# A change to a kernel

A Trainium2 kernel in Tile. Each change is traced through the code before it is run; then its result is given, and at the end why.

## The inputs

The reference program's inputs, by name, type and shape:

~~~text
x: float32 [16, 96, 64, 64]
L0_conv_fc1_w: float32 [96, 96]
L0_conv_fc1_b: float32 [96]
L0_conv_fc1_s: float32 [96]
L0_conv_fc1_t: float32 [96]
L0_conv_ew: float32 [192, 192]
L0_conv_eb: float32 [192]
L0_conv_es: float32 [192]
L0_conv_et: float32 [192]
L0_conv_fc2_w: float32 [96, 192]
L0_conv_fc2_b: float32 [96]
L0_conv_fc2_s: float32 [96]
L0_conv_fc2_t: float32 [96]
L1_conv_ln_g: float32 [2, 96]
L1_conv_ln_b: float32 [2, 96]
L1_conv_in_w: float32 [2, 96, 384]
L1_conv_conv_w: float32 [2, 192, 4]
L1_conv_conv_b: float32 [2, 192]
L1_conv_xproj_w: float32 [2, 192, 38]
L1_conv_dt_w: float32 [2, 6, 192]
L1_conv_dt_b: float32 [2, 192]
L1_conv_A_log: float32 [2, 192, 16]
L1_conv_Dp: float32 [2, 192]
L1_conv_out_w: float32 [2, 192, 96]
L1_conv_gp_w: float32 [96, 96]
L1_conv_gp_b: float32 [96]
L1_conv_fus_w: float32 [96, 192]
L1_conv_fus_b: float32 [96]
L1_conv_bn_g: float32 [96]
L1_conv_bn_b: float32 [96]
~~~

## The kernel

This version passes the check below. Parts that the changes do not touch are left out, as marked.

~~~python
from collections import deque
from contextlib import ExitStack
from functools import partial
import concourse.bass as bass
import concourse.tile as tile
from concourse import mybir
from concourse.masks import make_identity
from concourse._compat import with_exitstack
F32 = mybir.dt.float32
U16 = mybir.dt.uint16
BF16 = mybir.dt.bfloat16
AF = mybir.ActivationFunctionType
ALU = mybir.AluOpType
AX = mybir.AxisListType
PSUM = bass.MemoryType.PSUM
DRAM = bass.MemoryType.DRAM
@with_exitstack
def tile_conv_knn_mamba(ctx: ExitStack, tc: tile.TileContext, w: dict, out: bass.AP):
    nc = tc.nc
    x = w["x"]
    NB, C, H, W = x.shape
    L = H * W
    WS = 8
    NN = WS * WS
    K = 9
    KO = K - 1
    NQ = H // WS
    NW = W // WS
    NP = NW // 2
    Q = 512
    QH = Q // 2
    QJ = Q // 128
    O = w["L0_conv_ew"].shape[1]
    NS = w["L1_conv_A_log"].shape[2]
    R = w["L1_conv_dt_w"].shape[1]
    D = w["L1_conv_dt_w"].shape[2]
    NL = w["L1_conv_ln_g"].shape[0]
    NT = w["L1_conv_conv_w"].shape[1]
    HALO = NT - 1
    CB = 64
    NB3 = D // CB
    NPR = NS // 2
    EPS = 1e-5
    assert C == 96 and O == 2 * C and D == 2 * C and WS * W == Q and D == 128 + CB and NN == CB
    const = ctx.enter_context(tc.tile_pool(name="const", bufs=1))
    dram1 = ctx.enter_context(tc.tile_pool(name="dram1", bufs=1, space=DRAM))
    dram = ctx.enter_context(tc.tile_pool(name="dram", bufs=3, space=DRAM))
    ident = const.tile([128, 128], F32, name="ident")
    make_identity(nc, ident)
    cmat = const.tile([C, C], F32, name="cmat")
    nc.vector.tensor_scalar(cmat, ident[:C, :C], -1.0 / C, None, ALU.add)
    node = const.tile([NN, 1], F32, name="node")
    nc.gpsimd.iota(node, pattern=[[0, 1]], base=0, channel_multiplier=1, allow_small_or_imprecise_dtypes=True)
    minus_node = const.tile([NN, 1], F32, name="minus_node")
    nc.vector.tensor_scalar(minus_node, node, -1.0, None, ALU.mult)
    neg1 = const.tile([128, 1], F32, name="neg1")
    nc.vector.memset(neg1, -1.0)
    eps_t = const.tile([128, 1], F32, name="eps_t")
    nc.vector.memset(eps_t, EPS)
    NOH = 2
    ohs = []
    for i in range(NOH):
        oh = const.tile([128, 2, NN, KO], F32, name=f"oh{i}")
# ... lines 64 to 68 left out
    NHS = 2
    own = const.tile([NN + 1, NN], F32, name="own")
# ... lines 71 to 73 left out
    for i in range(NHS):
        hs = const.tile([NN + 1, NW, NN], F32, name=f"hs{i}")
        nc.vector.tensor_scalar(hs[:NN], ident[:NN, :NN].unsqueeze(1).to_broadcast([NN, NW, NN]), -1e30, None, ALU.mult)
        hss.append(hs)
    def load(name, shape, src):
        t = const.tile(shape, F32, name=name)
        nc.sync.dma_start(out=t, in_=src)
        return t
    def column(name, key, n=1):
        src = w[key].rearrange("(n p o) -> p n o", n=n, o=1)
        return load(name, [C, n, 1], src)
    def compact(name, src):
        t = const.tile([128, 2], F32, name=name)
        src = src.rearrange("(p o) -> p o", o=1)
        nc.scalar.dma_start(out=t[:, 0:1], in_=src[:128])
        for h in range(2):
            nc.scalar.dma_start(out=t[h * CB : (h + 1) * CB, 1:2], in_=src[128:])
        return t
    def rows(name, src, n, pool=const):
        t = pool.tile([128, 3, n], F32, name=name)
        nc.vector.memset(t, 0.0)
        nc.scalar.dma_start(out=t[:, 0, :], in_=src[:128])
        for h in range(2):
            nc.scalar.dma_start(out=t[h * CB : (h + 1) * CB, 1 + h, :], in_=src[128:])
        return t
# ... lines 99 to 102 left out
    fc2T = rows("fc2T", w["L0_conv_fc2_w"], C)
    fc2_b, fc2_s, fc2_t = (column(f"fc2_{k}", f"L0_conv_fc2_{k}") for k in "bst")
    with tc.tile_pool(name="scales", bufs=1) as sp:
        srow = sp.tile([128, C], F32, name="fc2_srow")
# ... lines 107 to 111 left out
    ewd = const.tile([C, O], F32, name="ewd")
# ... lines 113 to 116 left out
    fold = const.tile([128, CB], F32, name="fold")
    nc.vector.tensor_tensor(fold, dup[:, 0], dup[:, 1], ALU.add)
    DT0 = 2 * NS
    PARTS = (0, 64, 96)
    ONE0 = PARTS[2] + NS
    bsel = const.tile([128, NPR, 128], BF16, name="bsel")
# ... lines 123 to 128 left out
    ones_cc = const.tile([C, C], F32, name="ones_cc")
    nc.vector.memset(ones_cc, 1.0)
    mhalf = const.tile([128, QJ], F32, name="mhalf")
    nc.vector.memset(mhalf, -0.5)
    NDA = 4
    das = [const.tile([128, NB3, Q], F32, name=f"da{i}") for i in range(NDA)]
    zeros = const.tile([128, NB3], F32, name="zeros")
    nc.vector.memset(zeros, 0.0)
    NHN = 2
    hns = []
    for i in range(NHN):
        t = const.tile([128, HALO + Q], F32, name=f"hn{i}")
        nc.vector.memset(t, 1.0)
        hns.append(t)
    dbl = const.tile([128, Q], F32, name="dbl")
    nc.vector.memset(dbl, 1.0)
    bparts = []
    for i in range(2):
        t = const.tile([128, Q], BF16, name=f"bparts{i}")
        nc.vector.memset(t, 0.0)
        bparts.append(t)
    conv_in, z_in, conv_b, xproj, dt_w, a_neg, dp_diag, out_w = ([] for _ in range(8))
    with tc.tile_pool(name="setup", bufs=2) as sp, tc.tile_pool(name="setup_ps", bufs=2, space=PSUM) as spp:
        for i in range(NL):
            iw = sp.tile([C, 2 * D], F32, tag="iw", name=f"in_w{i}")
            nc.scalar.dma_start(out=iw, in_=w["L1_conv_in_w"][i])
            g = sp.tile([C, 1], F32, tag="g", name=f"g{i}")
            nc.scalar.dma_start(out=g, in_=w["L1_conv_ln_g"][i].rearrange("(p o) -> p o", o=1))
            lb = sp.tile([C, C + 1], F32, tag="lb", name=f"lb{i}")
            nc.vector.memset(lb, 0.0)
            nc.scalar.dma_start(out=lb[:, C : C + 1], in_=w["L1_conv_ln_b"][i].rearrange("(p o) -> p o", o=1))
            gw = sp.tile([C, 2 * D], F32, tag="gw", name=f"gw{i}")
            nc.vector.tensor_scalar(gw, iw, g, None, ALU.mult)
            cm = sp.tile([C, C + 1], F32, tag="cm", name=f"cm{i}")
            nc.vector.memset(cm, 0.0)
            nc.vector.tensor_copy(cm[:, :C], cmat)
            pb = spp.tile([C + 1, 2 * D], F32, tag="pb", name=f"pb{i}")
            nc.tensor.matmul(pb, lhsT=cm, rhs=gw, start=True, stop=False)
            nc.tensor.matmul(pb, lhsT=lb, rhs=iw, start=False, stop=True)
            wz = const.tile([128, D], F32, name=f"z_in{i}")
            nc.vector.memset(wz, 0.0)
            nc.vector.tensor_copy(wz[: C + 1], pb[:, D:])
            z_in.append(wz)
            cw = sp.tile([C + 1, NT, D], F32, tag="cw", name=f"cw{i}")
            nc.scalar.dma_start(
                out=cw.rearrange("p k d -> p (k d)"),
                in_=w["L1_conv_conv_w"][i].rearrange("k d -> (k d)").unsqueeze(0).to_broadcast([C + 1, NT * D]),
            )
            wc = const.tile([128, NT, D], F32, name=f"conv_in{i}")
            nc.vector.memset(wc, 0.0)
            nc.vector.tensor_tensor(wc[: C + 1], cw, pb[:, :D].unsqueeze(1).to_broadcast([C + 1, NT, D]), ALU.mult)
            conv_in.append(wc)
            conv_b.append(compact(f"conv_b{i}", w["L1_conv_conv_b"][i]))
            xr = rows(f"xr{i}", w["L1_conv_xproj_w"][i], R + 2 * NS, sp)
            xp = const.tile([128, 3, ONE0], F32, name=f"xproj{i}")
            nc.vector.memset(xp, 0.0)
            for r, src, n in ((0, R, 2 * NS), (DT0, 0, R), (PARTS[1], R, NS), (PARTS[2], R, NS)):
                nc.vector.tensor_copy(xp[:, :, r : r + n], xr[:, :, src : src + n])
            xproj.append(xp)
            out_w.append(rows(f"out_w{i}", w["L1_conv_out_w"][i], C))
            dw = const.tile([128, D], F32, name=f"dt_w{i}")
            nc.vector.memset(dw, 0.0)
            nc.scalar.dma_start(out=dw[DT0 : DT0 + R], in_=w["L1_conv_dt_w"][i])
            nc.scalar.dma_start(out=dw[ONE0 : ONE0 + 1], in_=w["L1_conv_dt_b"][i].rearrange("(o d) -> o d", o=1))
            dt_w.append(dw)
            an = const.tile([128, NB3, NPR], F32, name=f"a{i}")
            for k in range(NB3):
                for h in range(2):
                    nc.scalar.dma_start(
                        out=an[h * CB : (h + 1) * CB, k, :],
                        in_=w["L1_conv_A_log"][i].rearrange("(k c) (n h) -> h k c n", c=CB, h=2)[h, k],
                    )
            nc.scalar.activation(an, an, AF.Exp)
            nc.vector.tensor_scalar(an, an, -1.0, None, ALU.mult)
            a_neg.append(an)
            dp = compact(f"dp{i}", w["L1_conv_Dp"][i])
            dd = const.tile([128, 2, 128], F32, name=f"dp_diag{i}")
            for j in range(2):
                nc.vector.tensor_scalar(dd[:, j, :], ident, dp[:, j : j + 1], None, ALU.mult)
            dp_diag.append(dd)
    gpT = load("gpT", [C, C], w["L1_conv_gp_w"])
    gp_b = column("gp_b", "L1_conv_gp_b")
    fusT = load("fusT", [C, 2, C], w["L1_conv_fus_w"].rearrange("(j p) o -> p j o", p=C))
    fus_b = column("fus_b", "L1_conv_fus_b")
    bn_g = column("bn_g", "L1_conv_bn_g")
    bn_b = column("bn_b", "L1_conv_bn_b")
    stats = const.tile([C, NB * NQ, nc.vector.BN_STATS_DIM], F32, name="stats")
    x1_d = [dram1.tile([C, L], F32, name=f"x1_d{b}") for b in range(NB)]
    o_d = [dram1.tile([C, L], F32, name=f"o_d{b}") for b in range(NB)]
    main = ExitStack()
    pr = main.enter_context(tc.tile_pool(name="ring", bufs=2))
    pb = main.enter_context(tc.tile_pool(name="ps_b", bufs=1, space=PSUM))
    pd = main.enter_context(tc.tile_pool(name="ps_d", bufs=1, space=PSUM))
    py = main.enter_context(tc.tile_pool(name="ps_y", bufs=1, space=PSUM))
    pm = main.enter_context(tc.tile_pool(name="ps_m", bufs=2, space=PSUM))
    seqs = {}
    between = deque()
    later = [[], []]
    late = []
    free = deque(range(NDA))
    unset = set(range(NDA))
    TABLE = object()
    means = {}
    gcs = {}
    NSEQ = 13
    def half(h):
        return slice(h * CB, (h + 1) * CB)
    closing, opening, uses = [], [], []
    def apart(products, use):
        closing.append((products, use))
    def close_steps():
        while closing:
            products, use = closing.pop(0)
            uses.append(partial(use, products()))
    def open_steps():
        for several in (uses, opening):
            while several:
                several.pop(0)()
    nodes_of = {}
    chosen_of = {}
    def nearest(b, q):
        nm = f"{b}_{q}"
        xr = pr.tile([C, Q], F32, tag="seq", name=f"x_{nm}", bufs=NSEQ)
# ... lines 252 to 255 left out
        pf = pm.tile([C, Q], F32, tag="mm", name=f"pf_{nm}")
        nc.tensor.matmul(pf, lhsT=fc1T, rhs=xr, start=True, stop=True)
        y = pr.tile([C, Q], F32, tag="y0", name=f"y_{nm}")
# ... lines 259 to 267 left out
        sq = pr.tile([C, Q], F32, tag="sq", name=f"sq_{nm}")
        nc.gpsimd.tensor_tensor(sq, y, y, ALU.mult)
        yield
        ss = pm.tile([C, Q], F32, tag="mm", name=f"ss_{nm}")
        nc.tensor.matmul(ss, lhsT=ones_cc, rhs=sq, start=True, stop=True)
        nc.scalar.copy(sq[0:1], ss[0:1])
        ss_d = dram.tile([1, Q], F32, tag="ss_d", name=f"ssd_{nm}")
        nc.sync.dma_start(out=ss_d, in_=sq[0:1])
        r4 = pr.tile([128, 2, QJ], F32, tag="r4", name=f"r4_{nm}")
# ... lines 277 to 284 left out
        r4_d = dram.tile([2, Q], F32, tag="r4_d", name=f"r4d_{nm}")
        nc.sync.dma_start(out=r4_d.rearrange("t (p j) -> p t j", j=QJ), in_=r4[:, 0:2])
        rn = pr.tile([C, Q], F32, tag="rs", name=f"rn_{nm}")
# ... lines 288 to 292 left out
        xn = pr.tile([C, Q], F32, tag="xn", name=f"xn_{nm}", bufs=1)
        nc.gpsimd.tensor_tensor(xn, y, rn, ALU.mult)
        yield
        sc = pm.tile([128, NP, NN], F32, tag="mm", name=f"sc_{nm}")
# ... lines 297 to 302 left out
        scs = pr.tile([128, NP, NN], F32, tag="scs", name=f"scs_{nm}", bufs=1)
        nc.scalar.copy(scs, sc)
        yield
        idx = pr.tile([128, NP, KO], U16, tag="idx", name=f"idx_{nm}")
        for p in range(NP):
            m1 = pr.tile([128, KO], F32, tag="m1", name=f"m1_{nm}_{p}")
            nc.vector.max(m1, scs[:, p, :])
            opening.append(partial(nc.vector.max_index, idx[:, p, :], m1, scs[:, p, :]))
            yield
        idx_d = dram.tile([NP, 128, KO], U16, tag="idx_d", name=f"idxd_{nm}")
        nc.sync.dma_start(out=idx_d.rearrange("p i k -> i p k"), in_=idx)
        chosen_of[b, q] = idx_d
    def most(out, g, at):
        nc.vector.tensor_reduce(out, g, AX.X, ALU.max)
        if at is not None:
            free.append(at)
    def edges(b, q):
        nm = f"{b}_{q}"
        y = nodes_of.pop((b, q))
        idx_d = chosen_of.pop((b, q))
        for hf in range(2):
            idb = pr.tile([NN, NP, NN * KO], U16, tag="idb", name=f"idb_{nm}_{hf}", bufs=1)
# ... lines 325 to 339 left out
            for p in range(2):
                pv = pm.tile([128, 2, O], F32, tag="mm", name=f"pv_{nm}_{hf}_{p}")
# ... lines 342 to 345 left out
                vu = pr.tile([128, 2, O], F32, tag="vu", name=f"vu_{nm}_{hf}_{p}")
# ... lines 347 to 349 left out
            if hf == 0:
                hqa = pr.tile([128, Q], F32, tag="hqa", name=f"hqa_{nm}", bufs=1)
                hqb = pr.tile([128, QH], F32, tag="hqb", name=f"hqb_{nm}", bufs=1)
                hqa4 = hqa.rearrange("p (r w c) -> p w r c", r=WS, w=NW)
                hqb4 = hqb.rearrange("p (r w c) -> p w r c", r=WS, w=NP)
            for p in range(2):
                ohw = [ohs[p][:, h].rearrange("j i k -> j (i k)") for h in range(2)]
                at = free.popleft()
                g3 = das[at]
                unset.add(at)
                for part in range(3):
                    t = pm.tile([128, Q], F32, tag="mm", name=f"t_{nm}_{hf}_{p}_{part}")
# ... lines 362 to 372 left out
                    later[1].append(
                        partial(
                            most,
                            hqb4[:, w2] if part == 2 else hqa4[:, 2 * w2 + part],
# ... lines 377 to 382 left out
            if hf == 1:
                t = pm.tile([128, Q], F32, tag="mm", name=f"ta_{nm}")
                nc.tensor.matmul(t, lhsT=ew1[:, :128], rhs=y, start=True, stop=True)
                sa = pr.tile([128, Q], F32, tag="sa", name=f"sa_{nm}", bufs=1)
# ... lines 387 to 393 left out
                t = pm.tile([128, QH], F32, tag="mm", name=f"tb_{nm}")
# ... lines 395 to 397 left out
                sb = pr.tile([128, QH], F32, tag="sb", name=f"sb_{nm}", bufs=1)
# ... lines 399 to 406 left out
            yield
            yield
        late.append(partial(nc.vector.tensor_tensor, hqa, hqa, sa, ALU.max))
        late.append(partial(nc.vector.tensor_tensor, hqb, hqb, sb, ALU.max))
        yield
        yield
        xr = seqs[b, q]
        def product():
            pf = pm.tile([C, Q], F32, tag="mm", name=f"pf2_{nm}")
            nc.tensor.matmul(pf, lhsT=fc2T[:, 0, :], rhs=hqa, start=True, stop=False)
            pf4 = pf.rearrange("o (r p h c) -> o h r p c", r=WS, h=2, c=WS)
            for h in range(2):
                nc.tensor.matmul(
                    pf4[:, h],
                    lhsT=fc2T[:, 1 + h, :],
                    rhs=hqb.rearrange("k (r p c) -> k r p c", r=WS, c=WS),
                    start=False,
                    stop=False,
                )
            nc.tensor.matmul(pf, lhsT=ident[:C, :C], rhs=xr, start=False, stop=True)
            return pf
        made2 = []
        apart(product, made2.append)
        yield
        if q == 0:
            means[b] = pr.tile([C, NQ], F32, tag="mean", name=f"mean_{b}")
# ... lines 433 to 436 left out
        yield
    def pooled(b):
        mean = pr.tile([C, 1], F32, tag="mean1", name=f"mean1_{b}")
        nc.vector.reduce_sum(mean, means.pop(b), AX.X)
        yield
        pg = pm.tile([C, 1], F32, tag="mm", name=f"pg_{b}")
        nc.tensor.matmul(pg, lhsT=gpT, rhs=mean, start=True, stop=True)
        yield
        gp = pr.tile([C, 1], F32, tag="gp", name=f"gp_{b}")
        nc.scalar.activation(gp, pg, AF.Relu, bias=gp_b[:, 0, :], scale=1.0 / L)
        yield
        gc = pr.tile([C, 1], F32, tag="gc", name=f"gc_{b}")
        def product():
            ps = pm.tile([C, 1], F32, tag="mm", name=f"pg2_{b}")
            nc.tensor.matmul(ps, lhsT=fusT[:, 1, :], rhs=gp, start=True, stop=True)
            return ps
        apart(product, lambda ps: nc.scalar.activation(gc, ps, AF.Identity, bias=fus_b[:, 0, :]))
        yield
        gcs[b] = gc
    items = [(b, i, k) for b in range(NB) for i in range(NL) for k in range(NQ)]
    NI = len(items)
    made = {}
    carried = {}
    def norm(n):
        b, i, k = items[n]
        nm = f"{b}_{i}_{k}"
        seq = seqs[b, k]
        hn = hns[n % NHN]
        if k == 0:
            nc.gpsimd.memset(hn[:, :HALO], 0.0)
        else:
            nc.gpsimd.tensor_copy(hn[:, :HALO], hns[(n - 1) % NHN][:, Q:])
        pc = pm.tile([C, Q], F32, tag="mm", name=f"pc_{nm}")
        nc.tensor.matmul(pc, lhsT=cmat, rhs=seq, start=True, stop=True)
        sq = pr.tile([C, Q], F32, tag="sq", name=f"sqv_{nm}")
        nc.scalar.activation(sq, pc, AF.Square)
        yield
        ps = pm.tile([C, Q], F32, tag="mm", name=f"pvar_{nm}")
        nc.tensor.matmul(ps, lhsT=ones_cc, rhs=sq, start=True, stop=True)
        rs = pr.tile([C, Q], F32, tag="rs", name=f"rs_{nm}")
        nc.scalar.activation(rs, ps, AF.Ln, bias=eps_t[:C], scale=1.0 / C)
        nc.scalar.activation(rs, rs, AF.Exp, scale=-0.5)
        yield
        nc.gpsimd.tensor_tensor(hn[:C, HALO:], seq, rs, ALU.mult)
    def prelude(n):
        b, i, k = items[n]
        nm = f"{b}_{i}_{k}"
        hn = hns[n % NHN]
        xc = pr.tile([128, Q + QH], F32, tag="xc", name=f"xc_{nm}")
        z = pr.tile([128, Q + QH], F32, tag="z", name=f"z_{nm}", bufs=4)
        def project(wt, taps, part, out, bias):
            ps = pm.tile([128, QH if part else Q], F32, tag="mm", name=f"pj{part}_{nm}_{taps}")
# ... lines 489 to 507 left out
        for part in range(2):
# ... lines 509 to 512 left out
        ps = pm.tile([ONE0, Q], F32, tag="mm", name=f"pd_{nm}")
# ... lines 514 to 521 left out
        c_d = dram.tile([NS, Q], F32, tag="c_d", name=f"cd_{nm}")
        nc.sync.dma_start(out=c_d, in_=dbl[NS : 2 * NS, :])
        e = pr.tile([128, Q + QH], F32, tag="e", name=f"e_{nm}", bufs=1)
        rl = pr.tile([128, Q + QH], F32, tag="rl", name=f"rl_{nm}", bufs=1)
        va = pm.tile([128, Q], F32, tag="mm", name=f"pdta_{nm}")
        nc.tensor.matmul(va, lhsT=dt_w[i][:, :128], rhs=dbl, start=True, stop=True)
        vb = pm.tile([128, QH], F32, tag="mm", name=f"pdtb_{nm}")
# ... lines 529 to 532 left out
        for v, cols in ((va, slice(0, Q)), (vb, slice(Q, Q + QH))):
# ... lines 534 to 536 left out
        nc.scalar.activation(e, e, AF.Exp, scale=-1.0)
        s1 = pr.tile([128, Q + QH], F32, tag="s1", name=f"s1_{nm}", bufs=1)
        nc.scalar.activation(s1, e, AF.Identity, bias=1.0)
        yield
        ln = pr.tile([128, Q + QH], F32, tag="ln", name=f"ln_{nm}", bufs=1)
        nc.scalar.activation(ln, s1, AF.Ln)
        nc.scalar.activation(s1, s1, AF.Identity, bias=neg1)
# ... lines 544 to 552 left out
        delta = pr.tile([128, NB3, Q], F32, tag="delta", name=f"delta_{nm}")
        doubled(delta, ln)
        u = pr.tile([128, NB3, Q], F32, tag="u", name=f"u_{nm}")
        nc.gpsimd.tensor_tensor(s1, ln, xc, ALU.mult)
        made[n] = (xc, z, bp, c_d, delta, u)
        yield
        doubled(u, s1)
        nc.gpsimd.tensor_tensor(bp[PARTS[2] : ONE0], dbl[PARTS[2] : ONE0], bp[PARTS[2] : ONE0], ALU.subtract)
    def doubled(t, src):
        for h in range(2):
            for k in range(2):
                nc.sync.dma_start(out=t[half(h), k, :], in_=src[half(k), :Q])
            for k in range(2):
                nc.sync.dma_start(out=t[half(h), 2, bass.ts(k, QH)], in_=src[half(k), Q:])
    def chosen(n, p):
        b, i, k = items[n]
        nm = f"{b}_{i}_{k}_{p}"
        _, _, _, c_d, delta, _ = made[n]
        ct = pr.tile([128, Q], F32, tag="ct", name=f"ct_{nm}", bufs=4)
        for h in range(2):
            nc.sync.dma_start(out=ct[half(h)], in_=c_d[2 * p + h : 2 * p + h + 1, :].to_broadcast([CB, Q]))
        at = free.popleft()
        da = das[at]
        if at in unset:
# ... lines 577 to 581 left out
    def carry(n):
        _, i, _ = items[n]
        first = pr.tile([128, NB3, NPR], F32, tag="first", name=f"first_{n}")
# ... lines 585 to 590 left out
        for part in range(2):
# ... lines 592 to 595 left out
    def bcast(n, p):
        bt = pb.tile([128, Q], F32, tag="bt", name=f"bt_{n}_{p}")
        nc.tensor.matmul(bt, lhsT=bsel[:, p, :], rhs=made[n][2], start=True, stop=True)
        return bt
    def times_b(n, p, bt):
        db = pd.tile([128, NB3, Q], F32, tag="db", name=f"db_{n}_{p}")
        nc.vector.tensor_tensor(db, made[n][5], bt.unsqueeze(1).to_broadcast([128, NB3, Q]), ALU.mult)
        return db
    def folded(n, p, hb, y):
        i = items[n][1]
        xc = made[n][0]
        if p == 0:
            nc.tensor.matmul(y[0], lhsT=dp_diag[i][:, 0, :], rhs=xc[:, :Q], start=True, stop=False)
            nc.tensor.matmul(y[1], lhsT=dp_diag[i][:, 1, :], rhs=xc[:, Q:], start=True, stop=False)
        for h in range(2):
            nc.tensor.matmul(y[0][half(h)], lhsT=fold, rhs=hb[:, h, :], start=False, stop=(p == NPR - 1))
        for h in range(2):
            nc.tensor.matmul(
                y[1][half(h)], lhsT=fold, rhs=hb[:, 2, bass.ts(h, QH)], start=False, stop=(p == NPR - 1)
            )
    def gates(n, y):
        z = made[n][1]
        return [
            partial(nc.vector.tensor_tensor, z[:, cols], z[:, cols], part, ALU.mult)
            for cols, part in zip((slice(0, Q), slice(Q, Q + QH)), y)
        ]
    def tail(n):
        b, i, k = items[n]
        nm = f"{b}_{i}_{k}"
        seq = seqs[b, k]
        z = made[n][1]
        def product():
            po = pm.tile([C, Q], F32, tag="mm", name=f"pow_{nm}")
            nc.tensor.matmul(po, lhsT=out_w[i][:, 0, :], rhs=z[:, :Q], start=True, stop=False)
            for h in range(2):
                nc.tensor.matmul(
                    po[:, bass.ts(h, QH)], lhsT=out_w[i][:, 1 + h, :], rhs=z[:, Q:], start=False, stop=False
                )
            nc.tensor.matmul(po, lhsT=ident[:C, :C], rhs=seq, start=False, stop=True)
            return po
        apart(product, lambda po: nc.scalar.copy(seq, po))
        del made[n]
        if i == NL - 1:
            yield
            yield
            po = pm.tile([C, Q], F32, tag="mm", name=f"po_{nm}")
            nc.tensor.matmul(po, lhsT=fusT[:, 0, :], rhs=seq, start=True, stop=True)
            o = pr.tile([C, Q], F32, tag="xn", name=f"o_{nm}", bufs=1)
            nc.scalar.activation(o, po, AF.Identity, bias=gcs[b])
            yield
            yield
            nc.vector.bn_stats(stats[:, b * NQ + k, :], o)
            nc.sync.dma_start(out=o_d[b][:, bass.ts(k, Q)], in_=o)
    def drain(*several):
        several = list(several)
        while several:
            open_steps()
            several = [g for g in several if next(g, several) is not several]
            close_steps()
            for rest in (*later, late):
                while rest:
                    rest.pop(0)()
        open_steps()
    main.enter_context(tc.manual_schedule())
    drain(nearest(0, 0))
    for q in range(NQ):
        drain(*([nearest(0, q + 1)] if q + 1 < NQ else []), *([edges(0, q)] if q < NQ - 2 else []))
    for n in range(2):
        drain(norm(n))
        drain(prelude(n))
    AHEAD = 2
    order = [(n, p) for n in range(NI) for p in range(NPR)]
    coming = deque(order)
    soon = {}
    def ahead():
        if coming:
            t = coming.popleft()
            soon[t] = chosen(*t)
    def step_on(several):
        kept = False
        for steps in list(several):
            step = next(steps, several)
            kept = kept or step is TABLE
            if step is several:
                several.remove(steps)
        return kept
    for _ in range(AHEAD):
# ... lines 683 to 685 left out
    going, preps = [edges(0, NQ - 2)], []
    held = False
    state = y = behind = None
    near_row = NQ
    edge_row = NQ - 1
    for _ in range(3):
        next(going[0])
    for m, (n, p) in enumerate(order):
        b, i, k = items[n]
        nm = f"{b}_{i}_{k}"
        after = order[m + 1] if m + 1 < len(order) else None
        if n % 2 == 1 and p == 5 and near_row < NB * NQ:
            going.append(nearest(*divmod(near_row, NQ)))
            near_row += 1
        if n % 2 == 1 and p == 5 and edge_row < NB * NQ:
            going.append(edges(*divmod(edge_row, NQ)))
            edge_row += 1
        between.extend(later[0])
        later = [later[1], []]
        if p == 0 and k == 0:
            state = pr.tile([128, NB3, NPR], F32, tag="state", name=f"state_{nm}")
# ... lines 707 to 714 left out
        ct, at = soon.pop((n, p))
# ... lines 716 to 721 left out
        if not acts and between and p not in (0, 1):
# ... lines 723 to 734 left out
        hb = pr.tile([128, NB3, Q], F32, tag="hb", name=f"hb_{nm}_{p}", bufs=3)
# ... lines 736 to 743 left out
        held = step_on(going)
# ... lines 745 to 748 left out
        if between and p in (4, 5):
# ... lines 750 to 752 left out
        if behind is not None:
            if p == 1:
                y = [
                    py.tile([128, Q], F32, tag="ya", name=f"ya_{nm}"),
                    py.tile([128, QH], F32, tag="yb", name=f"yb_{nm}"),
# ... lines 758 to 763 left out
        while not held and len(soon) < AHEAD and coming:
# ... lines 765 to 770 left out
    mv = const.tile([C, nc.vector.BN_AGGR_DIM], F32, name="mv")
    nc.vector.bn_aggr(mv, stats.rearrange("p n s -> p (n s)"))
    gain = const.tile([C, 1], F32, name="gain")
# ... lines 774 to 776 left out
    shift = const.tile([C, 1], F32, name="shift")
    nc.vector.tensor_tensor(shift, mv[:, 0:1], gain, ALU.mult)
    nc.vector.tensor_tensor(shift, bn_b[:, 0, :], shift, ALU.subtract)
    F = L // 2
    with tc.tile_pool(name="bn", bufs=3) as pn:
        for b in range(NB):
            for h in range(2):
                cols = bass.ts(h, F)
                o = pn.tile([C, F], F32, tag="o", name=f"bo_{b}_{h}")
                nc.sync.dma_start(out=o, in_=o_d[b][:, cols])
                r = pn.tile([C, F], F32, tag="r", name=f"br_{b}_{h}")
                nc.sync.dma_start(out=r, in_=x1_d[b][:, cols])
                nc.scalar.activation(o, o, AF.Identity, bias=shift, scale=gain)
                nc.vector.tensor_tensor(o, o, r, ALU.add)
                nc.scalar.dma_start(out=out[b].rearrange("c h w -> c (h w)")[:, cols], in_=o)
_SWAPPED = ("L1_conv_conv_w",)
_TRANSPOSED = ("L0_conv_fc1_w", "L0_conv_ew", "L0_conv_fc2_w", "L1_conv_gp_w", "L1_conv_fus_w")
def kernel(**inputs):
    import numpy as np
    import concourse.bacc as bacc
    from concourse.bass_utils import run_bass_kernel_spmd
    nc = bacc.Bacc("TRN2", target_bir_lowering=False, num_devices=1)
    arrays, aps = {}, {}
    for name, a in inputs.items():
        a = np.asarray(a)
        a = np.swapaxes(a, 1, 2) if name in _SWAPPED else a.T if name in _TRANSPOSED else a
        a = np.ascontiguousarray(a)
        arrays[f"in_{name}"] = a
        aps[name] = nc.dram_tensor(f"in_{name}", a.shape, mybir.dt.from_np(a.dtype), kind="ExternalInput").ap()
    out = nc.dram_tensor("out", arrays["in_x"].shape, F32, kind="ExternalOutput").ap()
    with tile.TileContext(nc) as tc:
        tile_conv_knn_mamba(tc, aps, out)
    r = run_bass_kernel_spmd(nc, [arrays], core_ids=[0])
    return r.results[0]["out"]
~~~

## The check

Each version is built for the chip and then run in the instruction-level simulator with its race detector on. The run must end, and the outputs must be finite and agree with the reference within bounds. A version can fail by a data race, a semaphore race, a deadlock, NaN or inf, wrong values, a read of memory that it has not written, or a refusal by the build. The simulator fills memory that was never written with NaN and refuses most reads of bytes that still belong to an earlier tile. Tile gives a tile its slot at its first write; tiles of one tag take their slots in the order in which the code first writes them, while other ready work may be reordered; a deadlock over slots is found when the kernel is built.

## Change 1, to the kernel above

~~~diff
--- before.py
+++ after.py
@@ -85,22 +85,21 @@
     def compact(name, src):
         t = const.tile([128, 2], F32, name=name)
         src = src.rearrange("(p o) -> p o", o=1)
-        nc.scalar.dma_start(out=t[:, 0:1], in_=src[:128])
+        nc.sync.dma_start(out=t[:, 0:1], in_=src[:128])
         for h in range(2):
-            nc.scalar.dma_start(out=t[h * CB : (h + 1) * CB, 1:2], in_=src[128:])
+            nc.sync.dma_start(out=t[h * CB : (h + 1) * CB, 1:2], in_=src[128:])
         return t
-    def rows(name, src, n, pool=const):
-        t = pool.tile([128, 3, n], F32, name=name)
-        nc.vector.memset(t, 0.0)
-        nc.scalar.dma_start(out=t[:, 0, :], in_=src[:128])
+    def rows(t, src, n):
+        nc.gpsimd.memset(t, 0.0)
+        nc.sync.dma_start(out=t[:, 0, :], in_=src[:128])
         for h in range(2):
-            nc.scalar.dma_start(out=t[h * CB : (h + 1) * CB, 1 + h, :], in_=src[128:])
+            nc.sync.dma_start(out=t[h * CB : (h + 1) * CB, 1 + h, :], in_=src[128:])
         return t
     fc1T = load("fc1T", [C, C], w["L0_conv_fc1_w"])
     fc1_b, fc1_s, fc1_t = (column(f"fc1_{k}", f"L0_conv_fc1_{k}") for k in "bst")
     ewT = load("ewT", [C, 2, O], w["L0_conv_ew"].rearrange("(j p) o -> p j o", p=C))
     e_b, e_s, e_t = (compact(f"e{k}", w[f"L0_conv_e{k}"]) for k in "bst")
-    fc2T = rows("fc2T", w["L0_conv_fc2_w"], C)
+    fc2T = rows(const.tile([128, 3, C], F32, name="fc2T"), w["L0_conv_fc2_w"], C)
     fc2_b, fc2_s, fc2_t = (column(f"fc2_{k}", f"L0_conv_fc2_{k}") for k in "bst")
     with tc.tile_pool(name="scales", bufs=1) as sp:
         srow = sp.tile([128, C], F32, name="fc2_srow")
@@ -147,71 +146,6 @@
         t = const.tile([128, Q], BF16, name=f"bparts{i}")
         nc.vector.memset(t, 0.0)
         bparts.append(t)
-    conv_in, z_in, conv_b, xproj, dt_w, a_neg, dp_diag, out_w = ([] for _ in range(8))
-    with tc.tile_pool(name="setup", bufs=2) as sp, tc.tile_pool(name="setup_ps", bufs=2, space=PSUM) as spp:
-        for i in range(NL):
-            iw = sp.tile([C, 2 * D], F32, tag="iw", name=f"in_w{i}")
-            nc.scalar.dma_start(out=iw, in_=w["L1_conv_in_w"][i])
-            g = sp.tile([C, 1], F32, tag="g", name=f"g{i}")
-            nc.scalar.dma_start(out=g, in_=w["L1_conv_ln_g"][i].rearrange("(p o) -> p o", o=1))
-            lb = sp.tile([C, C + 1], F32, tag="lb", name=f"lb{i}")
-            nc.vector.memset(lb, 0.0)
-            nc.scalar.dma_start(out=lb[:, C : C + 1], in_=w["L1_conv_ln_b"][i].rearrange("(p o) -> p o", o=1))
-            gw = sp.tile([C, 2 * D], F32, tag="gw", name=f"gw{i}")
-            nc.vector.tensor_scalar(gw, iw, g, None, ALU.mult)
-            cm = sp.tile([C, C + 1], F32, tag="cm", name=f"cm{i}")
-            nc.vector.memset(cm, 0.0)
-            nc.vector.tensor_copy(cm[:, :C], cmat)
-            pb = spp.tile([C + 1, 2 * D], F32, tag="pb", name=f"pb{i}")
-            nc.tensor.matmul(pb, lhsT=cm, rhs=gw, start=True, stop=False)
-            nc.tensor.matmul(pb, lhsT=lb, rhs=iw, start=False, stop=True)
-            wz = const.tile([128, D], F32, name=f"z_in{i}")
-            nc.vector.memset(wz, 0.0)
-            nc.vector.tensor_copy(wz[: C + 1], pb[:, D:])
-            z_in.append(wz)
-            cw = sp.tile([C + 1, NT, D], F32, tag="cw", name=f"cw{i}")
-            nc.scalar.dma_start(
-                out=cw.rearrange("p k d -> p (k d)"),
-                in_=w["L1_conv_conv_w"][i].rearrange("k d -> (k d)").unsqueeze(0).to_broadcast([C + 1, NT * D]),
-            )
-            wc = const.tile([128, NT, D], F32, name=f"conv_in{i}")
-            nc.vector.memset(wc, 0.0)
-            nc.vector.tensor_tensor(wc[: C + 1], cw, pb[:, :D].unsqueeze(1).to_broadcast([C + 1, NT, D]), ALU.mult)
-            conv_in.append(wc)
-            conv_b.append(compact(f"conv_b{i}", w["L1_conv_conv_b"][i]))
-            xr = rows(f"xr{i}", w["L1_conv_xproj_w"][i], R + 2 * NS, sp)
-            xp = const.tile([128, 3, ONE0], F32, name=f"xproj{i}")
-            nc.vector.memset(xp, 0.0)
-            for r, src, n in ((0, R, 2 * NS), (DT0, 0, R), (PARTS[1], R, NS), (PARTS[2], R, NS)):
-                nc.vector.tensor_copy(xp[:, :, r : r + n], xr[:, :, src : src + n])
-            xproj.append(xp)
-            out_w.append(rows(f"out_w{i}", w["L1_conv_out_w"][i], C))
-            dw = const.tile([128, D], F32, name=f"dt_w{i}")
-            nc.vector.memset(dw, 0.0)
-            nc.scalar.dma_start(out=dw[DT0 : DT0 + R], in_=w["L1_conv_dt_w"][i])
-            nc.scalar.dma_start(out=dw[ONE0 : ONE0 + 1], in_=w["L1_conv_dt_b"][i].rearrange("(o d) -> o d", o=1))
-            dt_w.append(dw)
-            an = const.tile([128, NB3, NPR], F32, name=f"a{i}")
-            for k in range(NB3):
-                for h in range(2):
-                    nc.scalar.dma_start(
-                        out=an[h * CB : (h + 1) * CB, k, :],
-                        in_=w["L1_conv_A_log"][i].rearrange("(k c) (n h) -> h k c n", c=CB, h=2)[h, k],
-                    )
-            nc.scalar.activation(an, an, AF.Exp)
-            nc.vector.tensor_scalar(an, an, -1.0, None, ALU.mult)
-            a_neg.append(an)
-            dp = compact(f"dp{i}", w["L1_conv_Dp"][i])
-            dd = const.tile([128, 2, 128], F32, name=f"dp_diag{i}")
-            for j in range(2):
-                nc.vector.tensor_scalar(dd[:, j, :], ident, dp[:, j : j + 1], None, ALU.mult)
-            dp_diag.append(dd)
-    gpT = load("gpT", [C, C], w["L1_conv_gp_w"])
-    gp_b = column("gp_b", "L1_conv_gp_b")
-    fusT = load("fusT", [C, 2, C], w["L1_conv_fus_w"].rearrange("(j p) o -> p j o", p=C))
-    fus_b = column("fus_b", "L1_conv_fus_b")
-    bn_g = column("bn_g", "L1_conv_bn_g")
-    bn_b = column("bn_b", "L1_conv_bn_b")
     stats = const.tile([C, NB * NQ, nc.vector.BN_STATS_DIM], F32, name="stats")
     x1_d = [dram1.tile([C, L], F32, name=f"x1_d{b}") for b in range(NB)]
     o_d = [dram1.tile([C, L], F32, name=f"o_d{b}") for b in range(NB)]
@@ -221,16 +155,102 @@
     pd = main.enter_context(tc.tile_pool(name="ps_d", bufs=1, space=PSUM))
     py = main.enter_context(tc.tile_pool(name="ps_y", bufs=1, space=PSUM))
     pm = main.enter_context(tc.tile_pool(name="ps_m", bufs=2, space=PSUM))
+    conv_in, z_in, conv_b, xproj, dt_w, a_neg, dp_diag, out_w = ([] for _ in range(8))
+    gpT = const.tile([C, C], F32, name="gpT")
+    fusT = const.tile([C, 2, C], F32, name="fusT")
+    gp_b, fus_b, bn_g, bn_b = (const.tile([C, 1, 1], F32, name=n) for n in ("gp_b", "fus_b", "bn_g", "bn_b"))
+    def weights():
+        made_of = []
+        for i in range(NL):
+            big, small = (das[2 * i + at].rearrange("p c q -> p (c q)") for at in range(2))
+            iw = big[:C, : 2 * D]
+            nc.sync.dma_start(out=iw, in_=w["L1_conv_in_w"][i])
+            g = small[:C, 0:1]
+            nc.sync.dma_start(out=g, in_=w["L1_conv_ln_g"][i].rearrange("(p o) -> p o", o=1))
+            lb = small[:C, 8 : C + 9]
+            nc.gpsimd.memset(lb, 0.0)
+            nc.sync.dma_start(out=lb[:, C : C + 1], in_=w["L1_conv_ln_b"][i].rearrange("(p o) -> p o", o=1))
+            cw = big[: C + 1, 4 * D :].rearrange("p (k d) -> p k d", d=D)
+            nc.sync.dma_start(
+                out=cw.rearrange("p k d -> p (k d)"),
+                in_=w["L1_conv_conv_w"][i].rearrange("k d -> (k d)").unsqueeze(0).to_broadcast([C + 1, NT * D]),
+            )
+            yield
+            conv_b.append(compact(f"conv_b{i}", w["L1_conv_conv_b"][i]))
+            yield
+            xr = small[:, 256 : 256 + 3 * (R + 2 * NS)].rearrange("p (t n) -> p t n", t=3)
+            rows(xr, w["L1_conv_xproj_w"][i], R + 2 * NS)
+            yield
+            ow = const.tile([128, 3, C], F32, name=f"out_w{i}")
+            out_w.append(rows(ow, w["L1_conv_out_w"][i], C))
+            yield
+            dw = const.tile([128, D], F32, name=f"dt_w{i}")
+            nc.gpsimd.memset(dw, 0.0)
+            nc.sync.dma_start(out=dw[DT0 : DT0 + R], in_=w["L1_conv_dt_w"][i])
+            nc.sync.dma_start(out=dw[ONE0 : ONE0 + 1], in_=w["L1_conv_dt_b"][i].rearrange("(o d) -> o d", o=1))
+            dt_w.append(dw)
+            yield
+            an = const.tile([128, NB3, NPR], F32, name=f"a{i}")
+            for k in range(NB3):
+                for h in range(2):
+                    nc.sync.dma_start(
+                        out=an[h * CB : (h + 1) * CB, k, :],
+                        in_=w["L1_conv_A_log"][i].rearrange("(k c) (n h) -> h k c n", c=CB, h=2)[h, k],
+                    )
+                yield
+            a_neg.append(an)
+            dp = compact(f"dp{i}", w["L1_conv_Dp"][i])
+            yield
+            made_of.append((big, small, iw, g, lb, cw, xr, dp))
+        for t, key in ((gp_b, "gp"), (fus_b, "fus"), (bn_b, "bn")):
+            nc.sync.dma_start(out=t, in_=w[f"L1_conv_{key}_b"].rearrange("(n p o) -> p n o", n=1, o=1))
+        nc.sync.dma_start(out=bn_g, in_=w["L1_conv_bn_g"].rearrange("(n p o) -> p n o", n=1, o=1))
+        nc.sync.dma_start(out=gpT, in_=w["L1_conv_gp_w"])
+        nc.sync.dma_start(out=fusT, in_=w["L1_conv_fus_w"].rearrange("(j p) o -> p j o", p=C))
+        yield
+        for i, (big, small, iw, g, lb, cw, xr, dp) in enumerate(made_of):
+            gw = big[:C, 2 * D : 4 * D]
+            nc.vector.tensor_scalar(gw, iw, g, None, ALU.mult)
+            cm = small[:C, 128 : C + 129]
+            nc.gpsimd.memset(cm, 0.0)
+            nc.gpsimd.tensor_copy(cm[:, :C], cmat)
+            yield
+            pj = pm.tile([C + 1, 2 * D], F32, tag="mm", name=f"pb{i}")
+            nc.tensor.matmul(pj, lhsT=cm, rhs=gw, start=True, stop=False)
+            nc.tensor.matmul(pj, lhsT=lb, rhs=iw, start=False, stop=True)
+            wz = const.tile([128, D], F32, name=f"z_in{i}")
+            nc.gpsimd.memset(wz, 0.0)
+            nc.vector.tensor_copy(wz[: C + 1], pj[:, D:])
+            z_in.append(wz)
+            wc = const.tile([128, NT, D], F32, name=f"conv_in{i}")
+            nc.gpsimd.memset(wc, 0.0)
+            nc.vector.tensor_tensor(wc[: C + 1], cw, pj[:, :D].unsqueeze(1).to_broadcast([C + 1, NT, D]), ALU.mult)
+            conv_in.append(wc)
+            yield
+            xp = const.tile([128, 3, ONE0], F32, name=f"xproj{i}")
+            nc.gpsimd.memset(xp, 0.0)
+            for r, src, n in ((0, R, 2 * NS), (DT0, 0, R), (PARTS[1], R, NS), (PARTS[2], R, NS)):
+                nc.gpsimd.tensor_copy(xp[:, :, r : r + n], xr[:, :, src : src + n])
+            xproj.append(xp)
+            yield
+            nc.scalar.activation(a_neg[i], a_neg[i], AF.Exp)
+            nc.gpsimd.tensor_scalar(a_neg[i], a_neg[i], -1.0, None, ALU.mult)
+            dd = const.tile([128, 2, 128], F32, name=f"dp_diag{i}")
+            for j in range(2):
+                nc.gpsimd.tensor_scalar(dd[:, j, :], ident, dp[:, j : j + 1], None, ALU.mult)
+            dp_diag.append(dd)
+            yield
     seqs = {}
     between = deque()
     later = [[], []]
     late = []
     free = deque(range(NDA))
     unset = set(range(NDA))
-    TABLE = object()
+    TABLE, SLOT, SPARE = object(), object(), object()
     means = {}
     gcs = {}
     NSEQ = 13
+    done = set()
     def half(h):
         return slice(h * CB, (h + 1) * CB)
     closing, opening, uses = [], [], []
@@ -308,18 +328,32 @@
             m1 = pr.tile([128, KO], F32, tag="m1", name=f"m1_{nm}_{p}")
             nc.vector.max(m1, scs[:, p, :])
             opening.append(partial(nc.vector.max_index, idx[:, p, :], m1, scs[:, p, :]))
-            yield
+            yield SLOT
         idx_d = dram.tile([NP, 128, KO], U16, tag="idx_d", name=f"idxd_{nm}")
         nc.sync.dma_start(out=idx_d.rearrange("p i k -> i p k"), in_=idx)
         chosen_of[b, q] = idx_d
+    def taken():
+        for rest in (between, later[0], later[1]):
+            while rest and not free:
+                (rest.popleft if rest is between else partial(rest.pop, 0))()()
+        return free.popleft()
     def most(out, g, at):
-        nc.vector.tensor_reduce(out, g, AX.X, ALU.max)
+        nc.vector.tensor_reduce(out(), g, AX.X, ALU.max)
         if at is not None:
             free.append(at)
     def edges(b, q):
         nm = f"{b}_{q}"
         y = nodes_of.pop((b, q))
         idx_d = chosen_of.pop((b, q))
+        maxima = []
+        def maximum(w, part):
+            if not maxima:
+                maxima.extend(
+                    pr.tile([128, n], F32, tag=f"hq{n}", name=f"hq{n}_{nm}", bufs=1) for n in (Q, QH)
+                )
+            if part == 2:
+                return maxima[1].rearrange("p (r w c) -> p w r c", r=WS, w=NP)[:, w]
+            return maxima[0].rearrange("p (r w c) -> p w r c", r=WS, w=NW)[:, 2 * w + part]
         for hf in range(2):
             idb = pr.tile([NN, NP, NN * KO], U16, tag="idb", name=f"idb_{nm}_{hf}", bufs=1)
             nc.sync.dma_start(
@@ -347,14 +381,9 @@
                 nc.scalar.copy(vu, pv)
                 vus.append(vu)
                 yield
-            if hf == 0:
-                hqa = pr.tile([128, Q], F32, tag="hqa", name=f"hqa_{nm}", bufs=1)
-                hqb = pr.tile([128, QH], F32, tag="hqb", name=f"hqb_{nm}", bufs=1)
-                hqa4 = hqa.rearrange("p (r w c) -> p w r c", r=WS, w=NW)
-                hqb4 = hqb.rearrange("p (r w c) -> p w r c", r=WS, w=NP)
             for p in range(2):
                 ohw = [ohs[p][:, h].rearrange("j i k -> j (i k)") for h in range(2)]
-                at = free.popleft()
+                at = taken()
                 g3 = das[at]
                 unset.add(at)
                 for part in range(3):
@@ -373,7 +402,7 @@
                     later[1].append(
                         partial(
                             most,
-                            hqb4[:, w2] if part == 2 else hqa4[:, 2 * w2 + part],
+                            partial(maximum, w2, part),
                             g.rearrange("p (r c k) -> p r c k", r=WS, k=KO),
                             at if part == 2 else None,
                         )
@@ -404,14 +433,15 @@
                     scale=e_s[:, 1:2],
                 )
             nc.scalar.preload_act_table_set("natural_log_exp_and_others")
-            yield
-            yield
-        late.append(partial(nc.vector.tensor_tensor, hqa, hqa, sa, ALU.max))
-        late.append(partial(nc.vector.tensor_tensor, hqb, hqb, sb, ALU.max))
-        yield
-        yield
+            yield SLOT
+            yield SLOT if hf == 1 else SPARE
+        late.append(lambda: nc.vector.tensor_tensor(maxima[0], maxima[0], sa, ALU.max))
+        late.append(lambda: nc.vector.tensor_tensor(maxima[1], maxima[1], sb, ALU.max))
+        yield SLOT
+        yield SLOT
         xr = seqs[b, q]
         def product():
+            hqa, hqb = maxima
             pf = pm.tile([C, Q], F32, tag="mm", name=f"pf2_{nm}")
             nc.tensor.matmul(pf, lhsT=fc2T[:, 0, :], rhs=hqa, start=True, stop=False)
             pf4 = pf.rearrange("o (r p h c) -> o h r p c", r=WS, h=2, c=WS)
@@ -427,13 +457,14 @@
             return pf
         made2 = []
         apart(product, made2.append)
-        yield
+        yield SLOT
         if q == 0:
             means[b] = pr.tile([C, NQ], F32, tag="mean", name=f"mean_{b}")
         nc.scalar.activation(
             xr, made2[0], AF.Identity, bias=fc2_b[:, 0, :], accum_out=means[b][:, q : q + 1]
         )
         nc.sync.dma_start(out=x1_d[b][:, bass.ts(q, Q)], in_=xr)
+        done.add((b, q))
         yield
     def pooled(b):
         mean = pr.tile([C, 1], F32, tag="mean1", name=f"mean1_{b}")
@@ -461,6 +492,7 @@
         b, i, k = items[n]
         nm = f"{b}_{i}_{k}"
         seq = seqs[b, k]
+        assert (b, k) in done
         hn = hns[n % NHN]
         if k == 0:
             nc.gpsimd.memset(hn[:, :HALO], 0.0)
@@ -571,7 +603,7 @@
         ct = pr.tile([128, Q], F32, tag="ct", name=f"ct_{nm}", bufs=4)
         for h in range(2):
             nc.sync.dma_start(out=ct[half(h)], in_=c_d[2 * p + h : 2 * p + h + 1, :].to_broadcast([CB, Q]))
-        at = free.popleft()
+        at = taken()
         da = das[at]
         if at in unset:
             nc.scalar.copy(da[:, :, 0], zeros)
@@ -649,6 +681,7 @@
     def drain(*several):
         several = list(several)
         while several:
+            next(loading, None)
             open_steps()
             several = [g for g in several if next(g, several) is not several]
             close_steps()
@@ -657,12 +690,27 @@
                     rest.pop(0)()
         open_steps()
     main.enter_context(tc.manual_schedule())
+    loading = weights()
+    def prepared(n):
+        yield from norm(n)
+        yield
+        yield from prelude(n)
+    def several_at_once(g, pace):
+        while True:
+            made = 0
+            while made < pace:
+                step = next(g, g)
+                if step is g:
+                    return
+                if step in (TABLE, SLOT):
+                    break
+                made += step is not SPARE
+            yield step
+    FIRST = 3
     drain(nearest(0, 0))
-    for q in range(NQ):
-        drain(*([nearest(0, q + 1)] if q + 1 < NQ else []), *([edges(0, q)] if q < NQ - 2 else []))
-    for n in range(2):
-        drain(norm(n))
-        drain(prelude(n))
+    for q in range(FIRST):
+        drain(nearest(0, q + 1), edges(0, q), *([prepared(q - 1)] if q else []))
+    drain(nearest(0, FIRST + 1))
     AHEAD = 2
     order = [(n, p) for n in range(NI) for p in range(NPR)]
     coming = deque(order)
@@ -683,23 +731,25 @@
         ahead()
     bt = bcast(*order[0])
     db = times_b(*order[0], bt)
-    going, preps = [edges(0, NQ - 2)], []
+    going, preps = [several_at_once(edges(0, FIRST), 3)], []
+    for _ in range(3):
+        next(going[0])
     held = False
     state = y = behind = None
-    near_row = NQ
-    edge_row = NQ - 1
-    for _ in range(3):
-        next(going[0])
+    rows_at = {}
+    for r in range(FIRST + 1, NB * NQ):
+        pace = 1 if r >= NQ else 2
+        at = NPR * (r - FIRST) - 3 if r < NQ else max(16 * (r - NQ) + 29, 14 * (r - NQ) + 39)
+        rows_at.setdefault(at, []).append((edges, r, 2 * pace - 1))
+        if r > FIRST + 1:
+            rows_at.setdefault(at - 16 // pace - pace + 1, []).append((nearest, r, pace))
     for m, (n, p) in enumerate(order):
         b, i, k = items[n]
         nm = f"{b}_{i}_{k}"
         after = order[m + 1] if m + 1 < len(order) else None
-        if n % 2 == 1 and p == 5 and near_row < NB * NQ:
-            going.append(nearest(*divmod(near_row, NQ)))
-            near_row += 1
-        if n % 2 == 1 and p == 5 and edge_row < NB * NQ:
-            going.append(edges(*divmod(edge_row, NQ)))
-            edge_row += 1
+        for layer0, r, pace in rows_at.pop(m, ()):
+            steps = layer0(*divmod(r, NQ))
+            going.append(several_at_once(steps, pace) if pace > 1 else steps)
         between.extend(later[0])
         later = [later[1], []]
         if p == 0 and k == 0:
@@ -761,7 +811,7 @@
             nc.gpsimd.tensor_copy(state[:, :, p : p + 1], hb[:, :, Q - 1 : Q])
         nc.gpsimd.tensor_tensor(hb, hb, ct.unsqueeze(1).to_broadcast([128, NB3, Q]), ALU.mult)
         behind = (n, p, hb)
-        while not held and len(soon) < AHEAD and coming:
+        while (not held or not soon) and len(soon) < AHEAD and coming:
             ahead()
     folded(*behind, y)
     for act in gates(NI - 1, y):
@@ -777,18 +827,28 @@
     shift = const.tile([C, 1], F32, name="shift")
     nc.vector.tensor_tensor(shift, mv[:, 0:1], gain, ALU.mult)
     nc.vector.tensor_tensor(shift, bn_b[:, 0, :], shift, ALU.subtract)
-    F = L // 2
-    with tc.tile_pool(name="bn", bufs=3) as pn:
+    NJ = C * L // (128 * 1024)
+    both = const.tile([C, 2, 4], F32, name="both")
+    for j, src in enumerate((gain, shift)):
+        nc.vector.tensor_copy(both[:, j], src.to_broadcast([C, 4]))
+    both_d = dram1.tile([2, 4 * C], F32, name="both_d")
+    nc.scalar.dma_start(out=both_d.rearrange("t (p j) -> p t j", j=4), in_=both)
+    spread = const.tile([128, 2, NJ], F32, name="spread")
+    nc.scalar.dma_start(out=spread, in_=both_d.rearrange("t (p j) -> p t j", j=NJ))
+    def flat(t):
+        return t.rearrange("c l -> (c l)").rearrange("(p f) -> p f", p=128)
+    with tc.tile_pool(name="bn", bufs=5) as pn:
         for b in range(NB):
-            for h in range(2):
-                cols = bass.ts(h, F)
-                o = pn.tile([C, F], F32, tag="o", name=f"bo_{b}_{h}")
-                nc.sync.dma_start(out=o, in_=o_d[b][:, cols])
-                r = pn.tile([C, F], F32, tag="r", name=f"br_{b}_{h}")
-                nc.sync.dma_start(out=r, in_=x1_d[b][:, cols])
-                nc.scalar.activation(o, o, AF.Identity, bias=shift, scale=gain)
-                nc.vector.tensor_tensor(o, o, r, ALU.add)
-                nc.scalar.dma_start(out=out[b].rearrange("c h w -> c (h w)")[:, cols], in_=o)
+            o = pn.tile([128, NJ, 1024], F32, tag="o", name=f"bo_{b}")
+            nc.sync.dma_start(out=o.rearrange("p j f -> p (j f)"), in_=flat(o_d[b]))
+            r = pn.tile([128, NJ, 1024], F32, tag="r", name=f"br_{b}")
+            nc.sync.dma_start(out=r.rearrange("p j f -> p (j f)"), in_=flat(x1_d[b]))
+            for j in range(NJ):
+                nc.scalar.activation(
+                    o[:, j], o[:, j], AF.Identity, bias=spread[:, 1, j : j + 1], scale=spread[:, 0, j : j + 1]
+                )
+            nc.vector.tensor_tensor(o, o, r, ALU.add)
+            nc.scalar.dma_start(out=flat(out[b].rearrange("c h w -> c (h w)")), in_=o.rearrange("p j f -> p (j f)"))
 _SWAPPED = ("L1_conv_conv_w",)
 _TRANSPOSED = ("L0_conv_fc1_w", "L0_conv_ew", "L0_conv_fc2_w", "L1_conv_gp_w", "L1_conv_fus_w")
 def kernel(**inputs):
~~~

### Trace

1. Hunks in order.
- `compact` and `rows` move their loads to `nc.sync`. `rows` takes a ready tile and clears it with `nc.gpsimd.memset`.
- The `setup` and `setup_ps` pools go. A generator `weights()` makes the same operands, with scratch in `das[0..3]` and its PSUM tile in tag `mm`.
- - `SLOT`, `SPARE` and `done` are new. `nearest` and `edges` yield those marks.
- `taken()` replaces `free.popleft()`. `hqa`/`hqb` become the lazy tiles `hq512`/`hq256`, bufs=1.
- `norm` asserts `(b, k) in done`, and `drain` calls `next(loading, None)` each round.
- - The opening order changes: rows 0..2 drain with `prepared(0)` and `prepared(1)`, and the `edges` of rows 3 to 7 enter the main loop through `several_at_once`.
- `rows_at` starts later rows. The final pass uses a flat [128, 3072] layout, with gain and shift spread through DRAM.

2. Scratch layout. `das` tiles hold 3*512 = 1536 floats. In `big`, `iw` takes 0:384, `gw` 384:768 and `cw` 768:1536. That is NT*D = 768 for NT = 4. In `small`, `g` is 0:1, `lb` 8:105, `cm` 128:225, and `xr` starts at 256. Nothing overlaps, and with NL = 2 the indices 2*i+at are 0..3. `xr` is cleared on 128 partitions and then loaded. `lb` is cleared before its last column is loaded. `cm` is cleared over 97 columns before 96 are copied. Each byte read has a writer.

3. Engine legality. The moved GpSimd operations (`memset`, `tensor_copy`, `tensor_scalar`) use SBUF only. The two reads of `pj` stay on `nc.vector`, with one PSUM input each. `pj` is [97, 384] F32, 1536 bytes, within one bank. Its group is start=True then start=False over the same area. Legal.

4. Could `edges(0, 0)` overwrite `das[0]` before `weights` has used it? `free` starts 0,1,2,3, and `taken()` gives `das[0]` to hf 0, p 0. `weights` yields 1+1+1+1+1+3+1 = 9 times per layer, 18 in all, and once more. So call 20 writes `gw` of layer 0, call 21 is the last use of `das[0]`, call 22 of `das[1]`, call 25 of `das[2]` and call 26 of `das[3]`. Calls equal drain rounds. `nearest` shows 7 yields, with several more spans left out. `rows_at` gives a pace-1 `nearest` 16 main steps before its `edges`, so a length near 16 is consistent with the schedule. Then `drain(nearest(0, 0))` gives about 17 calls, and `edges(0, 0)` has its hidden index work plus two `vu` yields before it takes `das[0]`. The four takes come in the same order as the last uses. The margin rests on left-out yields, so the printed lines neither show the overwrite nor fully exclude it.

5. Is the loading complete before its readers? The first reader is `prepared(0)`, in the drain of q = 1. By then the drains of `nearest(0, 0)` and of `edges(0, 0)` have run. With lengths of about 17 and above 14, they exceed 28 calls. `made_of` order gives `conv_in[0]`, `xproj[0]` and `a_neg[0]` before layer 1. Present.

6. Does `pj` strain tag `mm`, bufs=2? `close_steps()` may leave a product pending until `open_steps()`, and `next(loading)` falls between them. One pending product plus `pj` is two slots. `pj` is read out in the same call that makes it. While loading runs only `nearest` and one `edges` are live, and the only printed `apart` among them is at the end of `edges`. Two fit.

7. Does `norm` meet its assertion? `prepared(0)` runs at q=1 after the drain holding `edges(0, 0)`, and `prepared(1)` at q=2 after `edges(0, 1)`. Item 2 needs row 2, drained at q=2. Item 3 needs row 3, whose `edges` starts before m=0 with three triple steps and then runs at pace 3. Row 15, the last of b=1: at = max(16*7+29, 14*7+39) = 141. The old code started it at n=17, p=5, also m=141. The ends agree; row 8 starts at 39 against 29 before, while item 16 is far off at m near 112.

8. Rings. Row 13's `nearest` starts at 109-16 = 93. Its `seq` slot was row 0's, last used by the tail of item 8, near m=72..80. Tag `y0`, bufs=2: `nearest(0, 5)` starts at m=4 while row 4's `y` is kept, so row 3's must be finished. `edges(0, 3)` has up to 9 primed steps plus up to 12 by then. The last `y` read is late in hf 1. Plausible, but the exact step is in left-out lines.

9. Could a deferred maximum run after `late` or the product? The tail keeps one step each: `yield SLOT` twice, `late.append`, `yield SLOT` twice, then `apart`. `several_at_once` breaks on SLOT, so main-step spacing after the last g tile equals the old one. The hf 0 gap is squeezed, but those maxima are queued first. `taken()` runs pending `most` calls when `free` is empty, in queue order, and each writes its own window of `maxima`. `(rest.popleft if ... else partial(rest.pop, 0))()()` pops and then calls. The queues drain slower at p 0 and 1, and starts at m=39, 67 and 81 shift that alignment. The line consuming `late` is left out.

10. `hq512` with bufs=1: it is first written at the first `most`, after the previous row's product if rows are 8 steps apart and `edges` ends in time. Laziness moves the tile calls later; the first write stays at the first `most`. `product` unpacks `maxima` when run, after it is filled.

11. Does `taken()` ever meet an empty `free` with nothing pending? The scan holds at most AHEAD=2 tiles, the current one among them, leaving two. `edges` holds tiles only with `most` calls queued, after its parts are written. `(not held or not soon)` guarantees one entry for `soon.pop`.

12. The final pass. C*L/(128*1024) = 3 for L = 4096. Block j of partition p starts at element 1024(3p+j), channel (3p+j)//4. `both_d` holds each channel 4 times, and `spread[p, t, j]` reads element 3p+j, the same channel. First p=0: channel 0; p=1, j=0..2: 0,1,1; last p=127, j=2: 383//4 = 95. Gain goes to `scale` and shift to `bias`. Correct.

13. Space: `bn` takes 2*5*12288 = 122880 bytes. The `ring` tags printed sum to roughly 134 KiB beside the same `const`. Whether `main` is closed before `bn` is in left-out lines. If it is, `bn` fits in what the ring freed.

14. Weighing. The arithmetic, operands, assertions and final indexing close. The riskiest new access is the scratch in `das` against the first `edges`. It is supported by the matching order of takes and last uses in step 4, with its margin in unseen yields. The `y0` and `late` timings are the next risks. Nothing printed leads to a certain fault, so the forecast is a pass with moderate doubt.

Verdict before the run: it passes the check (chance of passing: 70 in 100).

### Result

The version deadlocked.

~~~text
DeadlockException: Deadlock detected!
Tile y_1_0_2464 (needed by I-2465, InstActivation from kernel.py::280) is waiting for a slot of tag 'y0' of pool 'ring' (bufs=2); all of that tag's slots are held by y_0_6_1769, y_0_7_2193.
Tile t_0_6_1_1_1_2502 (needed by I-2503, InstMatmult from kernel.py::392) is waiting for a slot of tag 'mm' of pool 'ps_m' (bufs=2); all of that tag's slots are held by pf_1_0_2462, t_0_6_1_1_0_2499.
If the tiles on a line above must be live at the same time, raise bufs= for their tag or give some of them another tag.
  line 867, in kernel: with tile.TileContext(nc) as tc:
~~~

## Trying a fix

The activation writing `y_1_0` waits for a `y0` slot; `y_0_6` and `y_0_7` hold both. So `pf_1_0` keeps an `mm` slot, and the matmul into `t_0_6_1_1_1` waits. Row 6's `y` is still read by the later `ta` matmul in `edges(0, 6)`. With NPR = 8, `rows_at` starts `edges(0, 6)` at m=21 and `nearest(0, 7)` at 20, but `nearest(1, 0)` at 39-16 = 23, two steps after row 6's edges. The changed line `rows_at.setdefault(at - 16 // pace - pace + 1, ...)` subtracts row 8's slow lead from a start that lies among fast rows. With the tag and its two buffers kept, the repair must put the first write after row 6's last read. Continuing the fast spacing, 4, 12, 20, 28, does so and leaves the edges' start at 39. A third buffer would cost 2 KiB where space is tight.

~~~diff
--- before.py
+++ after.py
@@ -743,5 +743,6 @@
         rows_at.setdefault(at, []).append((edges, r, 2 * pace - 1))
         if r > FIRST + 1:
-            rows_at.setdefault(at - 16 // pace - pace + 1, []).append((nearest, r, pace))
+            start = NPR * (r - FIRST) - 12 if r <= NQ else at - 16
+            rows_at.setdefault(start, []).append((nearest, r, 2 if r <= NQ else 1))
     for m, (n, p) in enumerate(order):
         b, i, k = items[n]
~~~

`nearest(1, 0)` now starts at m=28, when `edges(0, 6)` has had seven calls and likely passed its last read of `y`. At pace 2 it keeps the phase of rows 5 to 7 and has eleven steps before its edges. No tile grows. Rows from 10 on start 12 steps after the edges two rows back; their left-out yields may hide another `y0` or `hq512` deadlock, and later races remain possible. Chance of passing: 66 in 100.

The patched version deadlocked.

~~~text
DeadlockException: Deadlock detected!
Tile o_0_1_1_5277 (needed by I-5278, InstActivation from kernel.py::676) is waiting for a slot of tag 'xn' of pool 'ring' (bufs=1); all of that tag's slots are held by xn_1_4_5273.
Tile sc_1_4_5309 (needed by I-5310, InstMatmult from kernel.py::319) is waiting for a slot of tag 'mm' of pool 'ps_m' (bufs=2); all of that tag's slots are held by po_0_1_1_5275, pvar_0_1_5_5304.
If the tiles on a line above must be live at the same time, raise bufs= for their tag or give some of them another tag.
  line 868, in kernel: with tile.TileContext(nc) as tc:
~~~

### A second try, on top of the first

The first fault is gone and another one that it hid shows: `y_1_0` no longer waits. The activation into `o_0_1_1` waits for the only `xn` slot, held by `xn_1_4`. It therefore keeps `po_0_1_1`; with `pvar_0_1_5` also live, the `mm` tag is full, and `sc_1_4`, whose matmuls read `xn_1_4`, cannot start. `nearest` writes `xn` in one step and reads it after a yield. `rows_at` starts row 12 at 95-16 = 79; item 9 ends at m=79, so its tail likely writes `o` between that write and that read. The spacing of 14 in the change moved this row off the old phase of 5 modulo 8. A repair must separate `o` from `xn` without more space. In the last layer `seq` is dead after the `po` matmul, so it can hold the result.

~~~diff
--- before.py
+++ after.py
@@ -673,10 +673,9 @@
             po = pm.tile([C, Q], F32, tag="mm", name=f"po_{nm}")
             nc.tensor.matmul(po, lhsT=fusT[:, 0, :], rhs=seq, start=True, stop=True)
-            o = pr.tile([C, Q], F32, tag="xn", name=f"o_{nm}", bufs=1)
-            nc.scalar.activation(o, po, AF.Identity, bias=gcs[b])
-            yield
-            yield
-            nc.vector.bn_stats(stats[:, b * NQ + k, :], o)
-            nc.sync.dma_start(out=o_d[b][:, bass.ts(k, Q)], in_=o)
+            nc.scalar.activation(seq, po, AF.Identity, bias=gcs[b])
+            yield
+            yield
+            nc.vector.bn_stats(stats[:, b * NQ + k, :], seq)
+            nc.sync.dma_start(out=o_d[b][:, bass.ts(k, Q)], in_=seq)
     def drain(*several):
         several = list(several)
~~~

Only `nearest` now writes tag `xn`, so no tail can wait for it. The activation follows the matmul that reads `seq`, and both later reads follow the activation. The `seq` slot is held a few steps longer, but row 13 takes row 0's only at m=93, after item 8's tail. No space is added. Rows 8 to 11 have passed `y0`; later phases, left-out lines and races in the simulator remain the risk. Chance of passing: 73 in 100.

The patched version passed the check.

The pass confirms the two patches together. The first run had only shown the `y0` block gone; the second patch ran on top of it, not on a chip. Both cure orderings: `nearest(1, 0)` gives up its start at 23, and `seq` is held longer. "Rows from 10 on start 12 steps after" is false: row 14 has 14, row 15 has 16. "A repair must separate" overstates: another start for row 12 could serve. The tail's timing and the step of row 6's last read of `y` were guesses at left-out lines.

## Why change 1 failed

The rule is in the message: a tile waits until a slot of its tag is free. So under `tc.manual_schedule()`, where a blocked instruction holds up everything behind it on its engine, and unless another slot of the tag comes free, the last reads of the tile that holds the slot have to come, in code order, before the new tile's first write wherever the blocked work, or what is queued behind it, also holds what those reads need. In the passing kernel `edges(0, 6)` had 3 primed steps and trips 0 to 13, 17 in all, before `nearest(1, 0)` started at m = 13.

The second fault follows the same rule with one slot: `o_0_1_1` was to be first written between the write of `xn_1_4` and its read, while `po_0_1_1` and `pvar_0_1_5` held both `mm` slots, one of which that read needed. The old starts, all 5 modulo 8, likely kept the tail's `o` outside that gap.

On a chip. The build stops while the instructions are being ordered, so no program exists and nothing reaches a chip.

The trace in hindsight. Step 8 was too narrow, and the pass forecast in step 14 was wrong. Step 8 tested tag `y0` only for `nearest(0, 5)`, called that "Plausible", and did not test the tag for any other row.

The printed formulas single out row 6, though how many trips its last read of `y` needs rests on left-out yields. From the start of `edges` for row r to the first step of `nearest` for row r+2, row 3 has 3 primed trips plus m = 0 to 4, which is eight. Rows 4 and 5 have eight each. Row 6 has only 21 to 23, three. The seam is `if r < NQ else`, where the lead of `nearest` over its `edges` also grows from 9 trips to 16.

Step 7 compared row 8's `edges` start, 39 against 29, but not what its `nearest` start left for row 6. Step 6 examined `mm` only during loading.

No step looked at tag `xn`, which `nearest` and the last layer's `tail` shared with `bufs=1`. Step 9 saw that the new starts shift an alignment, but applied this only to the deferred maxima. The patched version takes `tail` off that tag.

To carry over. When a change re-times generators that share a tag, tabulate for every row the steps its last reader gets before the slot's next tile is first written, above all where the start formula switches branch. With `bufs=1`, check also each other generator that writes the tag between a write and its read. Check too whether the blocked instruction leaves a slot of another tag held that this reader still needs.
